# A change to a kernel

A Trainium2 kernel in raw Bass. Each change is traced through the code before it is run; then its result is given, and at the end why.

## The inputs

From the reference program:

~~~python
kernel_name = 'mk_adj_ffn_d2_adj_r2_067f51'
~~~

The reference program's inputs, by name, type and shape:

~~~text
x: float32 [2048, 256]
adj: float32 [2048, 2048]
L0_gnn_W_sa: float32 [256, 256]
L0_gnn_a_sa: float32 [1, 512]
L0_gnn_W_gcnb: float32 [256, 256]
L0_gnn_b_gcnb: float32 [256]
L0_gnn_Wa: float32 [1, 512]
L0_gnn_ba: float32 [1]
L0_gnn_Wb: float32 [1, 512]
L0_gnn_bb: float32 [1]
L0_ffn_gate_w: float32 [256, 8]
L0_ffn_gate_b: float32 [8]
L0_ffn_w1: float32 [8, 256, 1024]
L0_ffn_b1: float32 [8, 1024]
L0_ffn_w2: float32 [8, 1024, 256]
L0_ffn_b2: float32 [8, 256]
L1_gnn_W: float32 [4, 64, 64]
L1_gnn_V: float32 [4, 2, 64, 1]
L1_gnn_enc_bn_gamma: float32 [256]
L1_gnn_enc_bn_beta: float32 [256]
L1_gnn_enc_mlp_W: float32 [256, 256]
L1_gnn_enc_mlp_b: float32 [256]
L1_gnn_enc_mlp_bn_gamma: float32 [256]
L1_gnn_enc_mlp_bn_beta: float32 [256]
L1_gnn_dec_mlp_W: float32 [256, 256]
L1_gnn_dec_mlp_b: float32 [256]
L1_gnn_dec_mlp_bn_gamma: float32 [256]
L1_gnn_dec_mlp_bn_beta: float32 [256]
L1_ffn_Wg: float32 [256, 8]
L1_ffn_bg: float32 [8]
L1_ffn_W1: float32 [8, 256, 1024]
L1_ffn_b1: float32 [8, 1024]
L1_ffn_W2: float32 [8, 1024, 256]
L1_ffn_b2: float32 [8, 256]
~~~

## The kernel

This version passes the check below. Parts that the changes do not touch are left out, as marked.

~~~python
from contextlib import ExitStack
import concourse.bass as bass
from concourse import mybir
F32 = mybir.dt.float32
BF16 = mybir.dt.bfloat16
F32R = mybir.dt.float32r
I32 = mybir.dt.int32
U32 = mybir.dt.uint32
ALU = mybir.AluOpType
ACT = mybir.ActivationFunctionType
AX_X = mybir.AxisListType.X
P = 128
N = 2048
NT = N // P
D = 256
KC = D // P
E = 8
F = 1024
FT = F // P
TOP = 2
BLK = 256
BT = BLK // P
NB = (TOP * N + E * (BLK - 1)) // BLK
ST = NB * BT
# ... lines 25 to 28 left out
ds = bass.ds
# ... lines 30 to 33 left out
class Shared:
    pass
class Chain:
    def __init__(self, eng, sem):
        self.eng, self.sem, self.count = eng, sem, 0
    def did(self, ins):
        ins.then_inc(self.sem, 1)
        self.count += 1
    def settle(self):
        self.eng.wait_ge(self.sem, self.count)
    def link(self, ins):
        self.did(ins)
        self.settle()
# ... lines 47 to 51 left out
def layer_norm_vector(k, dve, chain, var_ready, std_ready, tile_ready, x_ready=None):
# ... lines 53 to 60 left out
    chain.settle()
    v.tensor_scalar(k.ln_var[:], k.ln_mv[:, :, 1], LN_EPS, None, ALU.add).then_inc(var_ready, 1)
    dve.wait_ge(std_ready, 1)
    chain.link(v.reciprocal(k.ln_rstd[:], k.ln_std[:]))
    rstd_of(chain, v, k.ln_rstd[:], k.ln_var[:], k.ln_tmp[:], None)
    for n in range(NT):
        v.tensor_scalar(k.xn[:, n, :], k.x[:, n, :], k.ln_mv[:, n, 0:1], k.ln_rstd[:, n:n + 1],
                        ALU.subtract, ALU.mult).then_inc(tile_ready, 1)
# ... lines 69 to 75 stand in the diff
            pe.wait_ge(pair_sb, q - 1)
        for c in range(KC):
            for t in range(2):
# ... lines 79 to 84 stand in the diff
        k.nc.scalar.activation(k.xnT[:, :, q * 2 * P:(q + 1) * 2 * P],
                               ps[:, q % 2, :].rearrange("p (c t) -> p c t", c=KC), ACT.Copy).then_inc(pair_sb, 1)
def phase_load(k, I):
    nc = k.nc
    RING = 4
    with ExitStack() as ctx:
        adj_rows = ctx.enter_context(nc.sbuf_tensor("adj_rows", [P, RING, N], F32))
        vec_rows = ctx.enter_context(nc.sbuf_tensor("vec_rows", [VEC_ROWS, P], F32))
# ... lines 93 to 99 left out
        ps_xn = ctx.enter_context(nc.psum_tensor("ps_xn_a", [P, 2, 512], F32))
# ... lines 101 to 105 left out
        vec_ps, vec_sb, b1_sb, b1_out = k.sem("vec_ps"), k.sem("vec_sb"), k.sem("b1_sb"), k.sem("b1_out")
        dve_done, var_ready, std_ready = k.sem("dve_done_a"), k.sem("var_a"), k.sem("std_a")
        tile_ready, pair_ps, pair_sb = k.sem("tile_a"), k.sem("pair_ps_a"), k.sem("pair_sb_a")
# ... lines 109 to 123 left out
        with nc.Block() as block:
            @block.sync
            def _(sp):
                for q in range(4):
                    sp.dma_start(k.x[:, 4 * q:4 * q + 4, :], xv[:, 4 * q:4 * q + 4, :]).then_inc(x_in[q], 16)
                def load(i, u, first):
                    if not first:
                        sp.wait_ge(adj_ps, (i - RING + 1) * GR)
                    sp.dma_start(adj_rows[:, u, :], I["adj"][ds(i * P, P), :]).then_inc(adj_in[u], 16)
# ... lines 133 to 137 left out
                sp.wait_ge(b1_sb, 2)
                sp.dma_start(k.b1_dram, b1_cols[:]).then_inc(b1_out, 16)
                sp.wait_ge(b1_out, 16)
            @block.gpsimd
            def _(pool):
# ... lines 143 to 150 left out
                g.iota(iota_i[:], pattern=[[1, P]], base=0, channel_multiplier=0).then_inc(consts, 1)
                g.iota(lane_i[:], pattern=[[1, 1]], base=1, channel_multiplier=1).then_inc(consts, 1)
                g.iota(tile_i[:], pattern=[[1, TOP * NT]], base=0, channel_multiplier=0).then_inc(consts, 1)
                g.iota(spare_i[:], pattern=[[P, ST]], base=TOP * N + 1, channel_multiplier=1).then_inc(consts, 1)
                pool.wait_ge(consts, 8)
                g.tensor_copy(k.iota[:], iota_i[:]).then_inc(consts, 1)
                g.tensor_copy(k.lane_id[:], lane_i[:]).then_inc(consts, 1)
                g.tensor_copy(k.tile_id[:].rearrange("p c n -> p (c n)"), tile_i[:]).then_inc(consts, 1)
                g.tensor_copy(k.spare[:], spare_i[:]).then_inc(consts, 1)
            @block.scalar
            def _(act):
# ... lines 162 to 164 left out
                act.dma_start(b1_rows[:, 0, :], I["L0_ffn_b1"].rearrange("e (m p) -> (e m) p", p=P)).then_inc(rows_in, 16)
                act.dma_start(b1_rows[:, 1, :], I["L1_ffn_b1"].rearrange("e (m p) -> (e m) p", p=P)).then_inc(rows_in, 16)
# ... lines 167 to 172 left out
                for l in range(2):
                    nc.scalar.activation(b1_cols[:, l, :], ps_vec[:, 128 + 64 * l:192 + 64 * l], ACT.Copy).then_inc(b1_sb, 1)
# ... lines 175 to 206 left out
            def _(dve):
                chain = Chain(dve, dve_done)
                layer_norm_vector(k, dve, chain, var_ready, std_ready, tile_ready, x_in)
                with dve.Fori(0, NT) as i:
                    for g in (1, 3):
                        dve.wait_ge(adj_ps, i * GR + g + 1)
                        nc.vector.tensor_copy(k.adjT[:, 4 * g:4 * g + 4, ds(i * P, P)],
                                              ps_adj[:, g, :].rearrange("p (j t) -> p j t", j=4)).then_inc(adj_sb_dve, 1)
# ... lines 215 to 219 left out
def phase_gnn0(k, I):
    nc = k.nc
    HALF = NT // 2
# ... lines 223 to 225 left out
    with ExitStack() as ctx:
        def sb(name, shape, dt=F32):
            return ctx.enter_context(nc.sbuf_tensor(name, shape, dt))
# ... lines 229 to 251 left out
        with ExitStack() as pctx, nc.Block() as block:
# ... lines 253 to 256 left out
            def _(dve):
# ... lines 258 to 275 left out
                for n in range(NT):
# ... lines 277 to 280 left out
                    v.tensor_tensor(conv_lo[:, n, :], ps_c[:, n % 2, 0:W], conv_hi[:, n, :].bitcast(F32), ALU.subtract).then_inc(proj_sb, 1)
# ... lines 282 to 302 left out
            def _(act):
                for n in range(NT):
                    act.wait_ge(proj_ps, n + 1)
                    nc.scalar.activation(hA[:, n, 0:D], ps_h[:, n % 2, 0:D], ACT.Copy).then_inc(proj_h, 1)
                for q in range(4):
                    act.wait_ge(left_ps, q + 1)
                    nc.scalar.activation(s_left[:, q * 512:(q + 1) * 512], ps_left[:, q, :], ACT.Copy).then_inc(left_sb, 1)
        with ExitStack() as pctx, nc.Block() as block:
            ps = pctx.enter_context(nc.psum_tensor("ps_half", [P, HALF, 512], F32))
# ... lines 312 to 336 left out
            AHEAD = RING - 1
            @block.scalar
            def _(act):
# ... lines 340 to 355 left out
                for half in range(2):
                    for j in range(NT):
# ... lines 358 to 362 left out
                        if NT - 1 - AHEAD <= j:
                            step = j - (NT - 1 - AHEAD)
# ... lines 365 to 378 left out
            def _(dve):
                v = nc.vector
                def leaky(half, j):
# ... lines 382 to 384 left out
                    v.scalar_tensor_tensor(out=ebuf[:, j % RING, :], in0=zbuf[:, j % 2, :], scalar=0.01,
                                           in1=zbuf[:, j % 2, :], op0=ALU.mult, op1=ALU.max).then_inc(leaky_ready, 1)
                def mask_edge(half, j):
                    dve.wait_ge(exp_ready, half * NT + j + 1)
                    v.tensor_tensor(ebuf[:, j % RING, :], ebuf[:, j % RING, :], k.adjT[:, j, half * HW_:(half + 1) * HW_],
                                    ALU.mult).then_inc(edge_ready, 1)
                def conv_out(half):
                    for i in range(HALF):
                        dve.wait_ge(conv_ps, half * HALF + i + 1)
                        v.tensor_tensor(b[:, i, :], ps[:, i, 0:D], k.b_gcnb[:], ALU.add)
                        v.tensor_tensor(gate[:, i, :], ps[:, i, D:W], small[:, half * HALF + i, 1:3], ALU.add).then_inc(conv_sb, 1)
# ... lines 396 to 398 left out
                def half_end(half):
                    dve.wait_ge(gate_ready, half + 1)
                    v.tensor_scalar(gate[:], gate[:], 0.5, 0.5, ALU.mult, ALU.add).then_inc(half_chain, 1)
                    dve.wait_ge(edge_used, (half + 1) * NT)
                    v.tensor_scalar(inv[:], ps[:, :, D:D + 1].rearrange("p i o -> p (i o)"), 1e-5, None, ALU.add).then_inc(half_chain, 1)
# ... lines 404 to 406 left out
                    v.tensor_tensor(inv[:], inv[:], gate[:, :, 0], ALU.mult).then_inc(half_chain, 1)
                    dve.wait_ge(half_chain, half * 4 + 4)
                    for i in range(HALF):
                        if half:
                            dve.wait_ge(x_done, (half - 1) * HALF + i + 1)
                        v.tensor_scalar(a[:, i, :], ps[:, i, 0:D], inv[:, i:i + 1], None, ALU.mult).then_inc(att_sb, 1)
                    for i in range(HALF):
                        dve.wait_ge(att_sb, HALF + half * HALF + i + 1)
                        v.scalar_tensor_tensor(out=a[:, i, :], in0=b[:, i, :], scalar=gate[:, i, 1:2], in1=a[:, i, :],
                                               op0=ALU.mult, op1=ALU.add).then_inc(mix_ready, 1)
                    for i in range(HALF):
                        dve.wait_ge(sig_ready, half * HALF + i + 1)
                        v.tensor_scalar(a[:, i, :], a[:, i, :], 0.5, 0.5, ALU.mult, ALU.add).then_inc(sum_ready, 1)
# ... lines 420 to 429 left out
            def _(pool):
                for n in range(NT):
                    pool.wait_ge(sum_ready, n + 1)
                    nc.gpsimd.tensor_tensor(k.x[:, n, :], k.x[:, n, :], a[:, n % HALF, :], ALU.add).then_inc(x_done, 1)
def block_norm(k, name):
    nc = k.nc
    with ExitStack() as ctx, nc.Block() as block:
        ps_xn = ctx.enter_context(nc.psum_tensor("ps_xn_" + name, [P, 2, 512], F32))
        dve_done, var_ready, std_ready = k.sem("dve_done_" + name), k.sem("var_" + name), k.sem("std_" + name)
        tile_ready, pair_ps, pair_sb = k.sem("tile_" + name), k.sem("pair_ps_" + name), k.sem("pair_sb_" + name)
        @block.vector
        def _(dve):
            layer_norm_vector(k, dve, Chain(dve, dve_done), var_ready, std_ready, tile_ready)
        @block.scalar
        def _(act):
            layer_norm_sqrt(k, act, var_ready, std_ready)
            transpose_xn_scalar(k, act, ps_xn, pair_ps, pair_sb)
# ... lines 447 to 453 stand in the diff
        def sb(nm, shape, dt=F32):
            return ctx.enter_context(nc.sbuf_tensor(f"{nm}_{name}", shape, dt))
        prob = sb("prob", [P, NT, E])
        stat = sb("stat", [P, NT])
        top = sb("top", [P, NT, E])
        top_i = sb("top_i", [P, NT, E], U32)
        pick = sb("pick", [P, NT, TOP])
        hot = sb("hot", [P, TOP, NT, E])
        both = sb("both", [P, NT, E])
        ahead = sb("ahead", [P, 2, NT, E])
        total = sb("total", [P, NT, E])
        blocks = sb("blocks", [P, E])
        ends = sb("ends", [P, 2, E])
# ... lines 467 to 474 stand in the diff
        holder, token_f, wrap = sb("holder", [P, ST]), sb("token_f", [P, ST]), sb("wrap", [P, ST])
        ps_i = ctx.enter_context(nc.psum_tensor("ps_i" + name, [P, 512], F32))
        expert_f = sb("expert_f", [P, NB])
        ps_l = ctx.enter_context(nc.psum_tensor("ps_l" + name, [P, 512], F32))
        ps_c = ctx.enter_context(nc.psum_tensor("ps_c" + name, [P, 2, 512], F32))
# ... lines 480 to 506 stand in the diff
                    act.wait_ge(diff_ready, 1)
                    nc.scalar.activation(k.pair_w[:, :, 1], k.pair_w[:, :, 1], ACT.Exp).then_inc(diff_exp, 1)
# ... lines 509 to 514 stand in the diff
                over_e = lambda t: t.rearrange("p (n o) -> p n o", o=1).to_broadcast([P, NT, E])
                link(v.tensor_tensor(prob[:], ps_l[:, 0:NT * E].rearrange("p (n e) -> p n e", e=E),
                                     k.gate_b[:, layer, :].rearrange("p (o e) -> p o e", o=1).to_broadcast([P, NT, E]), ALU.add))
                link(v.tensor_reduce(stat[:], prob[:], AX_X, ALU.max))
                v.tensor_tensor(prob[:], prob[:], over_e(stat[:]), ALU.subtract).then_inc(shifted, 1)
                dve.wait_ge(exped, 1)
                link(v.tensor_reduce(stat[:], prob[:], AX_X, ALU.add))
                link(v.reciprocal(stat[:], stat[:]))
# ... lines 523 to 535 left out
                if layer == 0:
                    v.tensor_tensor(k.pair_w[:, :, 1], top[:, :, 1], top[:, :, 0], ALU.subtract).then_inc(diff_ready, 1)
# ... lines 538 to 553 left out
                    side = 1 - side
                link(v.tensor_scalar(expert_f[:, 0:E], k.iota[:, 0:E], float(BLK), None, ALU.mult))
                link(v.tensor_tensor(cmp8[:], ahead[:, side, NT - 1, :].rearrange("p (e o) -> p e o", o=1).to_broadcast([P, E, E]),
                                     expert_f[:, 0:E].rearrange("p (o b) -> p o b", o=1).to_broadcast([P, E, E]), ALU.is_gt))
                link(v.tensor_reduce(blocks[:], cmp8[:], AX_X, ALU.add))
                link(v.tensor_copy(ends[:, 0], blocks[:]))
                es = 0
                for sh in (1, 2, 4):
# ... lines 562 to 567 stand in the diff
                link(v.tensor_tensor(total[:], total[:], blocks[:].rearrange("p (o e) -> p o e", o=1).to_broadcast([P, NT, E]), ALU.add))
                link(v.tensor_tensor(total[:], total[:], ps_c[:, 0, 0:NT * E].rearrange("p (n e) -> p n e", e=E), ALU.add))
# ... lines 570 to 594 stand in the diff
                link(v.tensor_scalar(wrap[:], holder[:], 0.0, None, ALU.is_equal))
                link(v.tensor_tensor(wrap[:], wrap[:], k.spare[:], ALU.mult))
                chain.did(v.scalar_tensor_tensor(out=k.row_of[:], in0=wrap[:], scalar=-1.0, in1=holder[:], op0=ALU.add, op1=ALU.add))
                link(v.tensor_scalar(token_f[:], holder[:], -1.0, 0.0, ALU.add, ALU.max))
# ... lines 599 to 614 stand in the diff
    PAIRS = FT // 2
# ... lines 616 to 627 stand in the diff
        hid = sb("hid", [P, FT, BLK])
        hid_hi, hid_lo = sb("hid_hi", [P, FT, BLK], F32R), sb("hid_lo", [P, FT, BLK], F32R)
        res = sb("res", [P, 2, BT, D])
        ps_t = ctx.enter_context(nc.psum_tensor("ps_t" + name, [P, 512], F32))
# ... lines 632 to 671 stand in the diff
                    pe.wait_ge(rows_in[u], 16 * BT * (past + 1))
                    if one:
                        pe.wait_ge(rows_split, b)
                    for c in range(KC):
                        for s in range(BT):
                            ins = nc.tensor.transpose(ps_t[:, c * BLK + s * P:c * BLK + (s + 1) * P],
                                                      rows[:, u, s, c * P:(c + 1) * P], k.ident[:])
                    ins.then_inc(turned, 1)
                def products(b, u, past, one, more):
                    pe.wait_ge(rows_split, b + 1)
                    for m in range(FT):
                        if m % HC == 0:
                            pe.wait_ge(w1_split, b * 2 + m // HC + 1)
                        if one and m % 2 == 0:
                            pe.wait_ge(hid_full, (b - 1) * FT + m + 2)
# ... lines 687 to 694 left out
                    for m in range(FT):
                        if m % HC == 0:
                            pe.wait_ge(w2_split, b * 2 + m // HC + 1)
                        if m % 2 == 0:
                            pe.wait_ge(hid_split, b * PAIRS + m // 2 + 1)
                        for s in range(BT):
                            if one and m == 0:
                                pe.wait_ge(y_sb, (b - 1) * BT + s + 1)
# ... lines 703 to 715 left out
            def _(act):
                def high_w1(b, u, past, one):
                    act.wait_ge(w1_in[u], 32 * (past + 1))
                    for h in range(2):
# ... lines 720 to 722 left out
                        nc.scalar.activation(w1_hi[:, :, chunk], w1_sb[:, u, :, chunk], ACT.Copy).then_inc(w1_high, 1)
                def high_w2(b, u, past, h, one):
                    act.wait_ge(w2_in[u], 32 * (past + 1))
# ... lines 726 to 728 left out
                    nc.scalar.activation(w2_hi[:, chunk, :], w2_sb[:, u, chunk, :], ACT.Copy).then_inc(w2_high, 1)
# ... lines 730 to 734 left out
                def step(b, u, past, one, two, more=True):
                    for m in range(FT):
                        if m % 2 == 0:
                            act.wait_ge(hid_ps, b * PAIRS + m // 2 + 1)
                            if one:
                                act.wait_ge(hid_split, (b - 1) * PAIRS + m // 2 + 1)
                        nc.scalar.activation(hid[:, m, :], ps_h[:, m, :], ACT.Relu, bias=b1_sb[:, u, m:m + 1]).then_inc(hid_full, 1)
                        if m == 3:
                            high_w2(b, u, past, 1, one)
                    if more:
                        high_rows(b + 1, 1 - u, one)
                        high_w1(b + 1, 1 - u, past + u, True)
                        high_w2(b + 1, 1 - u, past + u, 0, True)
# ... lines 748 to 757 left out
            def _(dve):
                v = nc.vector
                def low_rows(b, u):
                    dve.wait_ge(rows_high, b + 1)
                    hi, lo = (t[:, u].rearrange("p c t -> p (c t)") for t in (rows_hi, rows_lo))
                    v.tensor_tensor(lo, ps_t[:], hi.bitcast(F32), ALU.subtract).then_inc(rows_split, 1)
                def low_w1(b, u, past):
                    for h in range(2):
                        dve.wait_ge(w1_high, b * 2 + h + 1)
                        chunk = slice(h * HC * P, (h + 1) * HC * P)
                        v.tensor_tensor(w1_lo[:, :, chunk], w1_sb[:, u, :, chunk], w1_hi[:, :, chunk].bitcast(F32),
                                        ALU.subtract).then_inc(w1_split, 1)
                def low_w2(b, u, h):
                    dve.wait_ge(w2_high, b * 2 + h + 1)
                    chunk = slice(h * HC, (h + 1) * HC)
                    v.tensor_tensor(w2_lo[:, chunk, :], w2_sb[:, u, chunk, :], w2_hi[:, chunk, :].bitcast(F32),
                                    ALU.subtract).then_inc(w2_split, 1)
                def step(b, u, past, one, two, more=True):
                    for q in range(PAIRS):
                        pair = slice(2 * q, 2 * q + 2)
                        dve.wait_ge(hid_full, b * FT + 2 * q + 2)
# ... lines 779 to 782 left out
                        v.tensor_tensor(hid_lo[:, pair, :], hid[:, pair, :], hid_hi[:, pair, :].bitcast(F32),
                                        ALU.subtract).then_inc(hid_split, 1)
# ... lines 785 to 790 left out
                    dve.wait_ge(w2_in[u], 32 * (past + 1))
                    dve.wait_ge(y_ps, b * 2 + 2)
                    if two:
                        dve.wait_ge(res_out[u], 16 * BT * past)
                    for s in range(BT):
                        v.tensor_tensor(res[:, u, s, :], ps_y[:, s, 0:D], b2_sb[:, u, :], ALU.add).then_inc(y_sb, 1)
# ... lines 797 to 806 left out
            def _(pool):
                def pick_tokens(b, u, two):
                    if two:
                        pool.wait_ge(turned, b - 1)
                    nc.gpsimd.tensor_copy(token_now[:, u, :], k.token_of[:, ds(b * BT, BT)]).then_inc(picked, 1)
# ... lines 812 to 815 left out
                def step(b, u, past, two, left=3):
                    pool.wait_ge(picked, b + (3 if left >= 2 else 1 + left))
                    if two:
                        pool.wait_ge(res_out[u], 16 * BT * past)
                    nc.gpsimd.tensor_copy(row_now[:, u, :], k.row_of[:, ds(b * BT, BT)]).then_inc(rows_picked, 1)
# ... lines 821 to 823 left out
                    pool.wait_ge(y_sb, (b + 1) * BT)
# ... lines 825 to 844 left out
def phase_combine(k, layer, out=None):
# ... lines 846 to 852 left out
        results = k.results[0:TOP * N, :].rearrange("(c n p) d -> p c n d", c=TOP, p=P)
        @block.scalar
        def _(act):
            for q in range(NT // FOUR):
                if q >= RING:
                    act.wait_ge(added, TOP * FOUR * (q - RING + 1))
                for c in range(TOP):
                    act.dma_start(got[:, q % RING, c], results[:, c, FOUR * q:FOUR * q + FOUR, :]).then_inc(fetched[q % RING], 16)
        @block.vector
        def _(dve):
            for q in range(NT // FOUR):
                dve.wait_ge(fetched[q % RING], 16 * TOP * (q // RING + 1))
                for c in range(TOP):
                    for t in range(FOUR):
                        n = FOUR * q + t
                        if c:
                            dve.wait_ge(added, TOP * FOUR * q + t + 1)
                        nc.vector.scalar_tensor_tensor(out=k.x[:, n, :], in0=got[:, q % RING, c, t, :], scalar=k.pair_w[:, n, c:c + 1],
                                                       in1=k.x[:, n, :], op0=ALU.mult, op1=ALU.add).then_inc(added, 1)
# ... lines 872 to 874 left out
            def _(sp):
                for q in range(4):
                    sp.wait_ge(added, TOP * 4 * (q + 1))
                    sp.dma_start(ov[:, 4 * q:4 * q + 4, :], k.x[:, 4 * q:4 * q + 4, :]).then_inc(stored, 16)
                sp.wait_ge(stored, 64)
def phase_gnn1_project(k, I, g):
    nc = k.nc
    with ExitStack() as ctx, nc.Block() as block:
        def sb(name, shape, dt=F32):
            return ctx.enter_context(nc.sbuf_tensor(name, shape, dt))
# ... lines 885 to 901 left out
        def _(sp):
            sp.dma_start(head_w[:], I["L1_gnn_W"].rearrange("(c g) d e -> (g d) c e", g=2)).then_inc(w_in, 16)
            for half in range(2):
                sp.dma_start(head_v[half * DH:(half + 1) * DH].rearrange("p c s e -> p c (s e)"),
                             I["L1_gnn_V"].rearrange("(c g) s e o -> g c (s e o)", g=2)[half:half + 1].to_broadcast([DH, KC, 2 * DH])).then_inc(w_in, 16)
            sp.dma_start(mlp_rows[:, 0], I["L1_gnn_enc_mlp_W"].rearrange("(c p) n -> p c n", p=P)).then_inc(w_in, 16)
            sp.dma_start(mlp_rows[:, 1], I["L1_gnn_dec_mlp_W"].rearrange("(c p) n -> p c n", p=P)).then_inc(w_in, 16)
            sp.dma_start(k.x_dram, k.x[:]).then_inc(x_away, 16)
            sp.wait_ge(x_away, 16)
        @block.gpsimd
        def _(pool):
            nc.gpsimd.memset(f1w[:], 0.0).then_inc(zeroed, 1)
            nc.gpsimd.memset(own_w[:], 0.0).then_inc(zeroed, 1)
            nc.gpsimd.memset(g.near[:, :, DH:2 * DH], 1.0).then_inc(ones_ready, 1)
            pool.wait_ge(ones_ready, 1)
# ... lines 917 to 968 left out
        def _(act):
            s = nc.scalar
            for l in range(2):
                act.wait_ge(turned, l + 1)
                s.activation(g.mlp_wT[:, l].rearrange("p c n -> p (c n)"), ps_w[:, 0, :], ACT.Copy).then_inc(turned_sb, 1)
            act.wait_ge(turned, 3)
            s.activation(g.head_wT[:].rearrange("p c n -> p (c n)"), ps_w[:, 1, 0:KC * P], ACT.Copy).then_inc(turned_sb, 1)
            for h in range(H):
                for q in range(4):
                    act.wait_ge(f1_ps, 4 * h + q + 1)
                    s.activation(g.f1[:, h, q * 512:(q + 1) * 512], ps_f[:, q, :], ACT.Copy).then_inc(f1_sb, 1)
def phase_attend(k, g, name, first):
# ... lines 981 to 990 left out
    with ExitStack() as ctx, nc.Block() as block:
        ps = ctx.enter_context(nc.psum_tensor("ps_att_" + name, [P, 2, N], F32))
# ... lines 993 to 997 left out
        def _(sp):
            with sp.Fori(0, H // 2) as hp:
                for q in range(2):
                    for j in KEPT:
                        m = nth_kept(q, j)
                        if first:
                            sp.wait_ge(edge_ready, hp * (2 * NT) + (q * NT + j + 1))
                            sp.dma_start(k.kept_dram[ds(hp * (2 * M) + m, 1)].rearrange("o p t -> p (o t)"), g.kept[:, m % 2, :]).then_inc(kept_moved[m % 2], 16)
                        else:
                            sp.wait_ge(kept_free, hp * (2 * M) + (m + 1))
                            sp.dma_start(g.kept[:, m % 2, :], k.kept_dram[ds(hp * (2 * M) + m, 1)].rearrange("o p t -> p (o t)")).then_inc(kept_moved[m % 2], 16)
            for u in range(2):
                sp.wait_ge(kept_moved[u], 16 * H * M // 2)
# ... lines 1011 to 1030 left out
        def _(pool):
            with pool.Fori(0, H // 2) as hp:
                for i, (q, j) in enumerate(steps):
                    qq, jj = steps[i - g.RING]
                    wrap = 1 if i < g.RING else 0
                    if jj in computed:
                        pool.wait_ge(edge_free, hp * (2 * C) + (nth(qq, jj) - wrap * 2 * C + 1 + g.RING))
                    else:
                        pool.wait_ge(kept_free, hp * (2 * M) + (nth_kept(qq, jj) - wrap * 2 * M + 1 + 2))
                    nc.gpsimd.tensor_copy(g.near[:, j % g.RING, 0:DH], k.xn[:, j, ds((hp * 2 + q) * DH, DH)]).then_inc(near_ready, 1)
# ... lines 1041 to 1066 left out
        def _(dve):
# ... lines 1068 to 1071 left out
            def copy_out(hp, q):
# ... lines 1073 to 1077 left out
                else:
                    chunks = lambda t, odd: t.rearrange("p (a b t) -> p a b t", b=2, t=512)[:, :, odd, :]
                    for odd in range(2):
                        ins = v.tensor_tensor(chunks(k.xnT[rows, hp, :], odd), chunks(ps[odd * DH:(odd + 1) * DH, q, :], odd),
# ... lines 1082 to 1117 left out
def phase_mlp(k, g, name, layer, pre_gamma, bias, gamma):
# ... lines 1119 to 1121 left out
    with ExitStack() as ctx, nc.Block() as block:
        stats = ctx.enter_context(nc.sbuf_tensor("stats_" + name, [P, KC, N // CH, 6], F32))
        mv = ctx.enter_context(nc.sbuf_tensor("mv_" + name, [P, KC, 2], F32))
        var = ctx.enter_context(nc.sbuf_tensor("var_" + name, [P, KC], F32))
        std = ctx.enter_context(nc.sbuf_tensor("std_" + name, [P, KC], F32))
# ... lines 1127 to 1129 left out
        ps = ctx.enter_context(nc.psum_tensor("ps_mlp_" + name, [P, KC, N], F32))
        dve_done, var_ready, std_ready = k.sem("dve_done_" + name), k.sem("var_" + name), k.sem("std_" + name)
# ... lines 1132 to 1135 left out
        past = len(pieces) if pre_elu else 0
# ... lines 1137 to 1140 left out
            def _(sp):
                sp.dma_start(k.x[:], k.x_dram).then_inc(x_back, 16)
                sp.wait_ge(x_back, 16)
        @block.vector
        def _(dve):
# ... lines 1146 to 1179 left out
            else:
# ... lines 1181 to 1183 left out
                for q, c in pieces:
                    x = part(k.xnT, q, c)
                    v.tensor_scalar(x, x, scale[:, c:c + 1], shift[:, c:c + 1], ALU.mult, ALU.add).then_inc(x_ready, 1)
# ... lines 1187 to 1195 left out
            for i in range(len(pieces)):
# ... lines 1197 to 1200 left out
                dve.wait_ge(neg_exp, past + i + 1)
# ... lines 1202 to 1213 left out
        def _(act):
# ... lines 1215 to 1219 left out
            else:
                act.wait_ge(var_ready, 1)
                s.activation(std[:], var[:], ACT.Sqrt).then_inc(std_ready, 1)
            def add_bias(i):
                q, c = pieces[i]
                act.wait_ge(mlp_ps, i + 1)
                s.activation(part(high, q, c), part(ps, q, c), ACT.Identity, bias=k.vec[:, bias + c:bias + c + 1]).then_inc(biased, 1)
            add_bias(0)
            for i, (q, c) in enumerate(pieces):
                if i + 1 < len(pieces):
                    add_bias(i + 1)
                act.wait_ge(neg_ready, past + i + 1)
                s.activation(part(low, q, c), part(low, q, c), ACT.Exp).then_inc(neg_exp, 1)
            act.wait_ge(var_ready, 1 if pre_elu else 2)
            s.activation(std[:], var[:], ACT.Sqrt).then_inc(std_ready, 1)
        @block.gpsimd
        def _(pool):
            for i, (q, c) in enumerate(pieces):
                pool.wait_ge(upper_ready, i + 1)
                y = part(high, q, c)
                nc.gpsimd.tensor_tensor(y, y, part(k.xnT, q, c), ALU.add).then_inc(sum_ready, 1)
        @block.tensor
        def _(pe):
            for q, c in pieces:
                pe.wait_ge(x_ready, KC * (q + 1))
                for kc in range(KC):
                    ins = nc.tensor.matmul(part(ps, q, c), g.mlp_wT[:, layer, kc, c * P:(c + 1) * P], part(k.xnT, q, kc),
                                           start=(kc == 0), stop=(kc == KC - 1))
                ins.then_inc(mlp_ps, 1)
def phase_back(k, g):
    nc = k.nc
    with ExitStack() as ctx, nc.Block() as block:
        ps = ctx.enter_context(nc.psum_tensor("ps_back", [P, 4, 512], F32))
        back_ps, back_sb = k.sem("back_ps"), k.sem("back_sb")
        @block.tensor
        def _(pe):
            for n in range(NT):
                if n >= 4:
                    pe.wait_ge(back_sb, n - 3)
                for c in range(KC):
                    ins = nc.tensor.matmul(ps[:, n % 4, c * P:(c + 1) * P], k.xnT[:, c, n * P:(n + 1) * P], g.head_wT[:, c, :],
                                           start=True, stop=True)
                ins.then_inc(back_ps, 1)
        @block.scalar
        def _(act):
            for n in range(NT):
                act.wait_ge(back_ps, n + 1)
                nc.scalar.activation(k.xn[:, n, :], ps[:, n % 4, 0:D], ACT.Copy).then_inc(back_sb, 1)
def phase_residual(k):
    nc = k.nc
    with ExitStack() as ctx, nc.Block() as block:
        ps = ctx.enter_context(nc.psum_tensor("ps_res", [P, 4, 512], F32))
        res_ps, res_sb = k.sem("res_ps"), k.sem("res_sb")
        @block.tensor
        def _(pe):
            for n in range(NT):
                if n >= 4:
                    pe.wait_ge(res_sb, n - 3)
                for c in range(KC):
                    ins = nc.tensor.transpose(ps[:, n % 4, c * P:(c + 1) * P], k.xnT[:, c, n * P:(n + 1) * P], k.ident[:])
                ins.then_inc(res_ps, 1)
        @block.vector
        def _(dve):
            for n in range(NT):
                dve.wait_ge(res_ps, n + 1)
                nc.vector.tensor_tensor(k.x[:, n, :], k.x[:, n, :], ps[:, n % 4, 0:D], ALU.add).then_inc(res_sb, 1)
def gnn1(k, I):
    nc = k.nc
    with ExitStack() as ctx:
        def sb(name, shape, dt=F32):
            return ctx.enter_context(nc.sbuf_tensor(name, shape, dt))
# ... lines 1291 to 1310 left out
def build(nc, I, out, stop=99):
    with ExitStack() as ctx:
        def sb(name, shape, dt=F32):
            return ctx.enter_context(nc.sbuf_tensor(name, shape, dt))
# ... lines 1315 to 1323 left out
        k.sem = new_sem
        k.xn_dram = nc.dram_tensor("xn_dram", [N, D], F32).ap()
        k.results = nc.dram_tensor("results", [TOP * N + NB * BLK, D], F32).ap()
        k.b1_dram = nc.dram_tensor("b1_dram", [P, 2, E * FT], F32).ap()
        k.x = sb("x", [P, NT, D])
        k.xn = sb("xn", [P, NT, D])
        k.xnT = sb("xnT", [P, KC, N])
        k.adjT = sb("adjT", [P, NT, N], BF16)
        k.ident, k.ones, k.before = sb("ident", [P, P]), sb("ones", [P, P]), sb("before", [P, P])
        k.iota = sb("iota", [P, P])
        k.lane_id, k.tile_id, k.spare = sb("lane_id", [P, 1]), sb("tile_id", [P, TOP, NT]), sb("spare", [P, ST])
        k.vec = sb("vec", [P, VEC_ROWS])
        k.gate_w, k.gate_b = sb("gate_w", [P, 2, KC, E]), sb("gate_b", [P, 2, E])
        k.ln_stats, k.ln_mv = sb("ln_stats", [P, NT, 6]), sb("ln_mv", [P, NT, 2])
        k.ln_var, k.ln_std, k.ln_rstd, k.ln_tmp = (sb(n, [P, NT]) for n in ("ln_var", "ln_std", "ln_rstd", "ln_tmp"))
        k.pair_w = sb("pair_w", [P, NT, TOP])
# ... lines 1340 to 1345 stand in the diff
            k.b_gcnb = gctx.enter_context(nc.sbuf_tensor("b_gcnb", [P, D], F32))
            k.type_bias = gctx.enter_context(nc.sbuf_tensor("type_bias", [P, 2], F32))
            phase_load(k, I)
# ... lines 1349 to 1358 stand in the diff
        if stop > 5:
# ... lines 1360 to 1368 stand in the diff
          "L1_gnn_enc_bn_gamma", "L1_gnn_enc_bn_beta", "L1_gnn_enc_mlp_W", "L1_gnn_enc_mlp_b", "L1_gnn_enc_mlp_bn_gamma",
          "L1_gnn_enc_mlp_bn_beta", "L1_gnn_dec_mlp_W", "L1_gnn_dec_mlp_b", "L1_gnn_dec_mlp_bn_gamma", "L1_gnn_dec_mlp_bn_beta",
          "L1_ffn_Wg", "L1_ffn_bg", "L1_ffn_W1", "L1_ffn_b1", "L1_ffn_W2", "L1_ffn_b2"]
def kernel(**inputs):
    import numpy as np
    import concourse.bacc as bacc
    from concourse.bass_utils import run_bass_kernel_spmd
# ... lines 1376 to 1385 left out
~~~

## The check

Each version is built for the chip and then run in the instruction-level simulator with its race detector on. The run must end, and the outputs must be finite and agree with the reference within bounds. A version can fail by a data race, a semaphore race, a deadlock, NaN or inf, wrong values, a read of memory that it has not written, or a refusal by the build. The simulator fills memory that was never written with NaN and refuses most reads of bytes that still belong to an earlier tile. The race detector takes semaphore waits and drains, with what follows from them, as order. Queue order serves between TensorE's matmuls and transposes, except in the row-tile case below; on another engine it does not order a compute instruction's write after an earlier compute instruction's read, whatever the distance. It also counts as data races, when nothing orders them, two engines on one PSUM bank and 32-partition quadrant, reads included; two matmuls from different row tiles of one tiling mode into one bank and quadrant; and two Pool instructions in which different Q7 cores both read or both write the same 16 partitions, the cores being counted from each operand's start partition. A wait on an engine's compute instruction covers its earlier compute instructions. Most reads of SBUF or PSUM bytes last written under another tensor's name are refused, padding included.

## Change 1, to the kernel above

~~~diff
--- before.py
+++ after.py
@@ -69,7 +69,7 @@
 def layer_norm_sqrt(k, act, var_ready, std_ready):
     act.wait_ge(var_ready, 1)
     k.nc.scalar.activation(k.ln_std[:], k.ln_var[:], ACT.Sqrt).then_inc(std_ready, 1)
-def transpose_xn_tensor(k, pe, ps, tile_ready, pair_ps, pair_sb):
+def transpose_xn_tensor(k, pe, ps, tile_ready, pair_ps, pair_sb, use=None):
     for q in range(NT // 2):
         pe.wait_ge(tile_ready, 2 * q + 2)
         if q >= 2:
@@ -79,6 +79,8 @@
                 ins = k.nc.tensor.transpose(ps[:, q % 2, c * 2 * P + t * P:c * 2 * P + (t + 1) * P],
                                             k.xn[:, 2 * q + t, c * P:(c + 1) * P], k.ident[:])
         ins.then_inc(pair_ps, 1)
+        if use is not None and q:
+            use(q - 1)
 def transpose_xn_scalar(k, act, ps, pair_ps, pair_sb):
     for q in range(NT // 2):
         act.wait_ge(pair_ps, q + 1)
@@ -447,7 +449,32 @@
         @block.tensor
         def _(pe):
             transpose_xn_tensor(k, pe, ps_xn, tile_ready, pair_ps, pair_sb)
-def phase_route(k, layer):
+def expert_weights(k, layer, I):
+    name = f"x{layer}"
+    w = Shared()
+    w.first, w.second, w.b2 = ((I["L0_ffn_w1"], I["L0_ffn_w2"], I["L0_ffn_b2"]) if layer == 0 else
+                               (I["L1_ffn_W1"], I["L1_ffn_W2"], I["L1_ffn_b2"]))
+    w.layer = layer
+    w.w1_sb = k.xn[:].rearrange("p (u c m) d -> p u c (m d)", u=2, c=KC)
+    w.w2_sb = k.xnT[:].rearrange("p u (m d) -> p u m d", d=D)
+    w.w1_in = [k.sem(f"w1_in{u}_{name}") for u in range(2)]
+    w.w2_in = [k.sem(f"w2_in{u}_{name}") for u in range(2)]
+    return w
+def load_expert(k, w, sp, b, u, before_w1=None, before_b1=None, before_w2=None, before_b2=None):
+    e = sp.value_load(k.expert[0:1, ds(b, 1)], min_val=0, max_val=E - 1)
+    if before_w1:
+        sp.wait_ge(*before_w1)
+    sp.dma_start(w.w1_sb[:, u], w.first[ds(e, 1)].rearrange("o (c p) f -> p (o c) f", p=P)).then_inc(w.w1_in[u], 16)
+    if before_b1:
+        sp.wait_ge(*before_b1)
+    sp.dma_start(k.b1_sb[:, u, :], k.b1_dram[:, w.layer, ds(e * FT, FT)]).then_inc(w.w1_in[u], 16)
+    if before_w2:
+        sp.wait_ge(*before_w2)
+    sp.dma_start(w.w2_sb[:, u], w.second[ds(e, 1)].rearrange("o (m p) d -> p (o m) d", p=P)).then_inc(w.w2_in[u], 16)
+    if before_b2:
+        sp.wait_ge(*before_b2)
+    sp.dma_start(k.b2_sb[:, u, :], w.b2[ds(e, 1), :].to_broadcast([P, D])).then_inc(w.w2_in[u], 16)
+def phase_route(k, layer, w):
     nc = k.nc
     name = f"r{layer}"
     with ExitStack() as ctx:
@@ -467,8 +494,7 @@
         cmp8 = sb("cmp8", [P, E, E])
         cmpb = sb("cmpb", [P, NB, E])
         slot_f, place = sb("slot_f", [P, TOP, NT]), sb("place", [P, TOP, NT])
-        step_f = sb("step_f", [P, ST + 1])
-        reach = sb("reach", [P, TOP, NT, ST + 1])
+        tile = sb("tile", [P, TOP, NT])
         at_tile = sb("at_tile", [P, TOP, NT, ST])
         tile_hot = sb("tile_hot", [P, TOP, NT, 2, ST], BF16)
         lane_hot = sb("lane_hot", [P, TOP, NT, P], BF16)
@@ -480,27 +506,38 @@
         logit_ps, shifted, exped = k.sem("logit_ps_" + name), k.sem("shifted_" + name), k.sem("exped_" + name)
         hot_ready, count_ps, diff_ready, diff_exp = (k.sem(s + name) for s in ("hot_", "count_ps_", "diff_", "diff_exp_"))
         dve_done, lanes_ready, holder_ps = k.sem("dve_done_" + name), k.sem("lanes_" + name), k.sem("holder_ps_" + name)
-        xn_out = k.sem("xn_out_" + name)
+        xn_out, at_tile_ready, tile_hot_ready, expert_ready = (k.sem(s + name) for s in ("xn_out_", "at_tile_", "tile_hot_", "expert_"))
+        ln_done, var_ready, std_ready = k.sem("ln_done_" + name), k.sem("var_" + name), k.sem("std_" + name)
+        tile_ready, pair_ps, pair_sb = k.sem("tile_" + name), k.sem("pair_ps_" + name), k.sem("pair_sb_" + name)
+        ps_xn = ctx.enter_context(nc.psum_tensor("ps_xn_" + name, [P, 2, 512], F32))
         flat = lambda t: t.rearrange("p n e -> p (n e)")
+        over = lambda t, n: t.rearrange("p c (n o) -> p c n o", o=1).to_broadcast([P, TOP, NT, n])
         with nc.Block() as block:
             @block.tensor
             def _(pe):
-                for n in range(NT):
-                    for c in range(KC):
-                        ins = nc.tensor.matmul(ps_l[:, n * E:(n + 1) * E], k.xnT[:, c, n * P:(n + 1) * P],
-                                               k.gate_w[:, layer, c, :], start=(c == 0), stop=(c == KC - 1))
-                ins.then_inc(logit_ps, 1)
+                def logits(q):
+                    pe.wait_ge(pair_sb, q + 1)
+                    for n in (2 * q, 2 * q + 1):
+                        for c in range(KC):
+                            ins = nc.tensor.matmul(ps_l[:, n * E:(n + 1) * E], k.xnT[:, c, n * P:(n + 1) * P],
+                                                   k.gate_w[:, layer, c, :], start=(c == 0), stop=(c == KC - 1))
+                    return ins
+                transpose_xn_tensor(k, pe, ps_xn, tile_ready, pair_ps, pair_sb, logits)
+                logits(NT // 2 - 1).then_inc(logit_ps, 1)
                 pe.wait_ge(hot_ready, 1)
                 nc.tensor.matmul(ps_c[:, 0, 0:NT * E], k.before[:], flat(both[:]), start=True, stop=True)
                 nc.tensor.matmul(ps_c[:, 1, 0:NT * E], k.ones[:], flat(both[:]), start=True, stop=True).then_inc(count_ps, 1)
                 for c in range(TOP):
                     pe.wait_ge(lanes_ready, c + 1)
+                    pe.wait_ge(tile_hot_ready, 1)
                     for n in range(NT):
                         ins = nc.tensor.matmul(ps_i[:, 0:2 * ST], lane_hot[:, c, n, :], tile_hot[:, c, n].rearrange("p h t -> p (h t)"),
                                                start=(c == 0 and n == 0), stop=(c == TOP - 1 and n == NT - 1))
                 ins.then_inc(holder_ps, 1)
             @block.scalar
             def _(act):
+                layer_norm_sqrt(k, act, var_ready, std_ready)
+                transpose_xn_scalar(k, act, ps_xn, pair_ps, pair_sb)
                 act.wait_ge(shifted, 1)
                 nc.scalar.activation(flat(prob[:]), flat(prob[:]), ACT.Exp).then_inc(exped, 1)
                 if layer == 0:
@@ -509,6 +546,7 @@
             @block.vector
             def _(dve):
                 v = nc.vector
+                layer_norm_vector(k, dve, Chain(dve, ln_done), var_ready, std_ready, tile_ready)
                 chain = Chain(dve, dve_done)
                 link = chain.link
                 dve.wait_ge(logit_ps, 1)
@@ -562,6 +600,11 @@
                     chain.did(v.tensor_copy(ends[:, 1 - es, 0:sh], ends[:, es, 0:sh]))
                     link(v.tensor_tensor(ends[:, 1 - es, sh:E], ends[:, es, sh:E], ends[:, es, 0:E - sh], ALU.add))
                     es = 1 - es
+                link(v.tensor_tensor(cmpb[:], k.iota[:, 0:NB].rearrange("p (b o) -> p b o", o=1).to_broadcast([P, NB, E]),
+                                     ends[:, es].rearrange("p (o e) -> p o e", o=1).to_broadcast([P, NB, E]), ALU.is_ge))
+                link(v.tensor_reduce(expert_f[:], cmpb[:], AX_X, ALU.add))
+                link(v.tensor_scalar(expert_f[:], expert_f[:], float(E - 1), None, ALU.min))
+                v.tensor_copy(k.expert[:], expert_f[:]).then_inc(expert_ready, 1)
                 link(v.tensor_tensor(blocks[:], ends[:, es], blocks[:], ALU.subtract))
                 link(v.tensor_scalar(blocks[:], blocks[:], float(BLK), None, ALU.mult))
                 link(v.tensor_tensor(total[:], ahead[:, side], total[:], ALU.subtract))
@@ -570,25 +613,19 @@
                 for c in range(TOP):
                     link(v.tensor_tensor(hot[:, c], hot[:, c], total[:], ALU.mult))
                     link(v.tensor_reduce(slot_f[:, c, :], hot[:, c], AX_X, ALU.add))
-                chain.did(v.tensor_scalar(step_f[:], k.iota[:, 0:ST + 1], float(P), None, ALU.mult))
+                link(v.tensor_scalar(tile[:], slot_f[:], 1.0 / P, -(P - 1) / (2.0 * P), ALU.mult, ALU.add))
+                link(v.tensor_scalar(tile[:], tile[:], float(2 ** 23), None, ALU.add))
+                link(v.tensor_scalar(tile[:], tile[:], -float(2 ** 23), None, ALU.add))
+                chain.did(v.scalar_tensor_tensor(out=place[:], in0=tile[:], scalar=-float(P), in1=slot_f[:], op0=ALU.mult, op1=ALU.add))
+                v.tensor_tensor(at_tile[:], over(tile[:], ST),
+                                k.iota[:, 0:ST].rearrange("p (c n t) -> p c n t", c=1, n=1).to_broadcast([P, TOP, NT, ST]),
+                                ALU.is_equal).then_inc(at_tile_ready, 1)
+                dve.wait_ge(at_tile_ready, 1)
+                chain.did(v.tensor_scalar(tile_hot[:, :, :, 0, :], at_tile[:], k.lane_id[:, 0:1], None, ALU.mult))
                 chain.settle()
-                over = lambda t, n: t.rearrange("p c (n o) -> p c n o", o=1).to_broadcast([P, TOP, NT, n])
-                link(v.tensor_tensor(reach[:], over(slot_f[:], ST + 1),
-                                     step_f[:].rearrange("p (c n t) -> p c n t", c=1, n=1).to_broadcast([P, TOP, NT, ST + 1]), ALU.is_ge))
-                chain.did(v.tensor_tensor(at_tile[:], reach[:, :, :, 0:ST], reach[:, :, :, 1:ST + 1], ALU.subtract))
-                link(v.tensor_reduce(place[:], reach[:], AX_X, ALU.add))
-                chain.did(v.tensor_scalar(tile_hot[:, :, :, 0, :], at_tile[:], k.lane_id[:, 0:1], None, ALU.mult))
-                chain.did(v.tensor_tensor(tile_hot[:, :, :, 1, :], at_tile[:], over(k.tile_id[:], ST), ALU.mult))
-                link(v.tensor_scalar(place[:], place[:], -float(P), float(P), ALU.mult, ALU.add))
-                link(v.tensor_tensor(place[:], place[:], slot_f[:], ALU.add))
                 for c in range(TOP):
                     v.tensor_tensor(lane_hot[:, c], place[:, c, :].rearrange("p (n o) -> p n o", o=1).to_broadcast([P, NT, P]),
                                     k.iota[:].rearrange("p (o t) -> p o t", o=1).to_broadcast([P, NT, P]), ALU.is_equal).then_inc(lanes_ready, 1)
-                link(v.tensor_tensor(cmpb[:], k.iota[:, 0:NB].rearrange("p (b o) -> p b o", o=1).to_broadcast([P, NB, E]),
-                                     ends[:, es].rearrange("p (o e) -> p o e", o=1).to_broadcast([P, NB, E]), ALU.is_ge))
-                link(v.tensor_reduce(expert_f[:], cmpb[:], AX_X, ALU.add))
-                link(v.tensor_scalar(expert_f[:], expert_f[:], float(E - 1), None, ALU.min))
-                link(v.tensor_copy(k.expert[:], expert_f[:]))
                 dve.wait_ge(holder_ps, 1)
                 link(v.tensor_copy(token_f[:], ps_i[:, 0:ST]))
                 link(v.scalar_tensor_tensor(out=holder[:], in0=ps_i[:, ST:2 * ST], scalar=float(P), in1=token_f[:], op0=ALU.mult, op1=ALU.add))
@@ -599,16 +636,27 @@
                 link(v.tensor_scalar(wrap[:], token_f[:], float(N), -float(N), ALU.is_ge, ALU.mult))
                 link(v.tensor_tensor(token_f[:], token_f[:], wrap[:], ALU.add))
                 link(v.tensor_copy(k.token_of[:], token_f[:]))
+            @block.gpsimd
+            def _(pool):
+                pool.wait_ge(at_tile_ready, 1)
+                nc.gpsimd.tensor_tensor(tile_hot[:, :, :, 1, :], at_tile[:], over(k.tile_id[:], ST), ALU.mult).then_inc(tile_hot_ready, 1)
             @block.sync
             def _(sp):
-                sp.dma_start(k.xn_dram.rearrange("(n p) d -> p n d", p=P), k.xn[:]).then_inc(xn_out, 16)
-                sp.wait_ge(xn_out, 16)
+                xd = k.xn_dram.rearrange("(n p) d -> p n d", p=P)
+                for q in range(4):
+                    sp.wait_ge(tile_ready, 4 * q + 4)
+                    sp.dma_start(xd[:, 4 * q:4 * q + 4, :], k.xn[:, 4 * q:4 * q + 4, :]).then_inc(xn_out, 16)
+                sp.wait_ge(xn_out, 64)
+                sp.wait_ge(logit_ps, 1)
+                sp.wait_ge(expert_ready, 1)
+                for b in range(2):
+                    load_expert(k, w, sp, b, b)
 def split_products(nc, out, w_parts, x_parts, start, stop):
     (w_hi, w_lo), (x_hi, x_lo) = w_parts, x_parts
     nc.tensor.matmul(out, w_hi, x_hi, start=start, stop=False)
     nc.tensor.matmul(out, w_hi, x_lo, start=False, stop=False)
     return nc.tensor.matmul(out, w_lo, x_hi, start=False, stop=stop)
-def phase_experts(k, layer, w1, w2, b2):
+def phase_experts(k, layer, w):
     nc = k.nc
     name = f"x{layer}"
     HC = FT // 2
@@ -616,12 +664,9 @@
     with ExitStack() as ctx:
         def sb(nm, shape, dt=F32):
             return ctx.enter_context(nc.sbuf_tensor(f"{nm}_{name}", shape, dt))
-        w1_sb = k.xn[:].rearrange("p (u c m) d -> p u c (m d)", u=2, c=KC)
-        w2_sb = k.xnT[:].rearrange("p u (m d) -> p u m d", d=D)
+        w1_sb, w2_sb, w1_in, w2_in, b1_sb, b2_sb = w.w1_sb, w.w2_sb, w.w1_in, w.w2_in, k.b1_sb, k.b2_sb
         w1_hi, w1_lo = sb("w1_hi", [P, KC, F], F32R), sb("w1_lo", [P, KC, F], F32R)
         w2_hi, w2_lo = sb("w2_hi", [P, FT, D], F32R), sb("w2_lo", [P, FT, D], F32R)
-        b1_sb = sb("b1", [P, 2, FT])
-        b2_sb = sb("b2", [P, 2, D])
         rows = sb("rows", [P, 2, BT, D])
         token_now, row_now = sb("token_now", [P, 2, BT], I32), sb("row_now", [P, 2, BT], I32)
         rows_hi, rows_lo = sb("rows_hi", [P, 2, KC, BLK], F32R), sb("rows_lo", [P, 2, KC, BLK], F32R)
@@ -632,40 +677,21 @@
         ps_h = ctx.enter_context(nc.psum_tensor("ps_h" + name, [P, FT, BLK], F32))
         ps_y = ctx.enter_context(nc.psum_tensor("ps_y" + name, [P, BT, 512], F32))
         rows_in = [k.sem(f"rows_in{u}_{name}") for u in range(2)]
-        w1_in = [k.sem(f"w1_in{u}_{name}") for u in range(2)]
-        w2_in = [k.sem(f"w2_in{u}_{name}") for u in range(2)]
         res_out = [k.sem(f"res_out{u}_{name}") for u in range(2)]
         turned, rows_high, rows_split = (k.sem(s + name) for s in ("turned_", "rows_high_", "rows_split_"))
         w1_high, w1_split, w2_high, w2_split = (k.sem(s + name) for s in ("w1_high_", "w1_split_", "w2_high_", "w2_split_"))
         hid_ps, hid_full, hid_high, hid_split = (k.sem(s + name) for s in ("hid_ps_", "hid_full_", "hid_high_", "hid_split_"))
         y_ps, y_sb = k.sem("y_ps_" + name), k.sem("y_sb_" + name)
         picked, rows_picked = k.sem("picked_" + name), k.sem("rows_picked_" + name)
-        def run(step, eng):
-            step(0, 0, 0, False, False)
-            step(1, 1, 0, True, False)
-            with eng.Fori(1, NB // 2) as g:
-                step(g * 2, 0, g, True, True)
-                step(g * 2 + 1, 1, g, True, True)
-            if NB % 2:
-                step(NB - 1, 0, NB // 2, True, True)
         with nc.Block() as block:
             @block.sync
             def _(sp):
-                def step(b, u, past, one, two):
-                    e = sp.value_load(k.expert[0:1, ds(b, 1)], min_val=0, max_val=E - 1)
-                    if two:
-                        sp.wait_ge(w1_split, (b - 1) * 2)
-                    sp.dma_start(w1_sb[:, u], w1[ds(e, 1)].rearrange("o (c p) f -> p (o c) f", p=P)).then_inc(w1_in[u], 16)
-                    if two:
-                        sp.wait_ge(hid_full, (b - 1) * FT)
-                    sp.dma_start(b1_sb[:, u, :], k.b1_dram[:, layer, ds(e * FT, FT)]).then_inc(w1_in[u], 16)
-                    if two:
-                        sp.wait_ge(w2_split, (b - 1) * 2)
-                    sp.dma_start(w2_sb[:, u], w2[ds(e, 1)].rearrange("o (m p) d -> p (o m) d", p=P)).then_inc(w2_in[u], 16)
-                    if two:
-                        sp.wait_ge(y_sb, (b - 1) * BT)
-                    sp.dma_start(b2_sb[:, u, :], b2[ds(e, 1), :].to_broadcast([P, D])).then_inc(w2_in[u], 16)
-                run(step, sp)
+                def step(b, u):
+                    load_expert(k, w, sp, b, u, (w1_split, (b - 1) * 2), (hid_full, (b - 1) * FT), (w2_split, (b - 1) * 2), (y_sb, (b - 1) * BT))
+                with sp.Fori(1, NB // 2) as g:
+                    step(g * 2, 0)
+                    step(g * 2 + 1, 1)
+                step(NB - 1, 0)
             @block.tensor
             def _(pe):
                 def turn(b, u, past, one):
@@ -1340,6 +1366,7 @@
         k.token_of = sb("token_of", [P, ST], I32)
         k.row_of = sb("row_of", [P, ST], I32)
         k.expert = sb("expert", [P, NB], I32)
+        k.b1_sb, k.b2_sb = sb("b1_sb", [P, 2, FT]), sb("b2_sb", [P, 2, D])
         with ExitStack() as gctx:
             k.w_cat = gctx.enter_context(nc.sbuf_tensor("w_cat", [P, KC, 2 * D + 6], F32))
             k.a_sa = gctx.enter_context(nc.sbuf_tensor("a_sa", [P, 2 * D], F32))
@@ -1349,10 +1376,10 @@
             if stop > 1:
                 phase_gnn0(k, I)
         if stop > 2:
-            block_norm(k, "n1")
-            phase_route(k, 0)
+            weights = expert_weights(k, 0, I)
+            phase_route(k, 0, weights)
         if stop > 3:
-            phase_experts(k, 0, I["L0_ffn_w1"], I["L0_ffn_w2"], I["L0_ffn_b2"])
+            phase_experts(k, 0, weights)
         if stop > 4:
             phase_combine(k, 0)
             clear_sems()
@@ -1360,9 +1387,9 @@
             block_norm(k, "n2")
             gnn1(k, I)
         if stop > 6:
-            block_norm(k, "n3")
-            phase_route(k, 1)
-            phase_experts(k, 1, I["L1_ffn_W1"], I["L1_ffn_W2"], I["L1_ffn_b2"])
+            weights = expert_weights(k, 1, I)
+            phase_route(k, 1, weights)
+            phase_experts(k, 1, weights)
             phase_combine(k, 1, out)
 INPUTS = ["x", "adj", "L0_gnn_W_sa", "L0_gnn_a_sa", "L0_gnn_W_gcnb", "L0_gnn_b_gcnb", "L0_gnn_Wa", "L0_gnn_ba", "L0_gnn_Wb", "L0_gnn_bb",
           "L0_ffn_gate_w", "L0_ffn_gate_b", "L0_ffn_w1", "L0_ffn_b1", "L0_ffn_w2", "L0_ffn_b2", "L1_gnn_W", "L1_gnn_V",
~~~

### Trace

**Step 1. Hunks in order.**
- `transpose_xn_tensor` gains `use`, called with `q - 1` after each pair's transposes except the first's.
- `block_norm` is followed by new `expert_weights` and `load_expert`: views over `k.xn`, `k.xnT`, semaphores `w1_in`, `w2_in`.
- `phase_route` drops `step_f` and `reach`, adds `tile` [P, 2, 16].
- New semaphores and `ps_xn` (2 banks). PE, ACT and DVE run the layer norm inside the route block.
- `k.expert` is computed earlier and signalled by `expert_ready`.
- Slot-to-tile arithmetic is rewritten: scale, add 2^23, subtract 2^23.
- Pool writes half 1 of `tile_hot`; SP stores `xn` in quarters and loads the experts of blocks 0 and 1.
- `phase_experts` takes `w`; SP starts at block 2. `k.b1_sb` and `k.b2_sb` become permanent. `build` drops two `block_norm` calls.

**Step 2. PE/ACT hand-over.** Does the callback deadlock? At q=0 PE waits `tile_ready >= 2`, transposes, increments `pair_ps`. At q=1 it transposes into bank 1, then `logits(0)` waits `pair_sb >= 1`, which ACT gives after `pair_ps >= 1`. At q=7: `pair_sb >= 6`, transposes, then `logits(6)` waits 7. After the loop `logits(7)` waits 8 and carries `logit_ps`. Every wait is for a copy whose transposes are already issued. The ACT order is sqrt, eight copies, then `shifted`; this is consistent.

**Step 3. PSUM.** `ps_i` 1, `ps_l` 1, `ps_c` 2, `ps_xn` 2: six banks of eight. ACT reads `ps_xn` bank q%2 while PE writes the other; PE returns to a bank only after `pair_sb >= q - 1`. `ps_l` accumulates one two-matmul group at a time, so a later start clearing the bank's bits harms no open group, as the Trainium skill's PSUM page describes it. DVE reads `ps_l` after `logit_ps`.

**Step 4. Weight DMA over `k.xn` and `k.xnT`.** `xn` readers are the transposes and four stores; `xnT` readers are the logits. SP waits `xn_out >= 64` (4 × 16), `logit_ps >= 1`, the last PE instruction of that work, and `expert_ready`. The final logits wait for `pair_sb = 8`, covering ACT's writes. The loads are therefore ordered. `value_load` reads `k.expert` only after `expert_ready`.

**Step 5. Expert counts.** NB = (4096 + 2040)//256 = 23. Route loads b=0 and b=1, giving each `w1_in[u]` 32. The loop runs g=1..10 for b=2..21, then `step(22, 0)`. At b=2 the waits are `w1_split >= 2`, `hid_full >= 8`, `w2_split >= 2`, `y_sb >= 2`, the same values as the removed `two` branch. ACT's `32 * (past + 1)` still matches.

**Step 6. Expert block on DVE.** `expert_f[:, 0:E]` was read by the linked `cmp8` comparison before it is overwritten. `ends[:, es]` is settled by the loop's link. `cmpb` and `expert_f` are linked at each stage and not rewritten afterwards.

**Step 7. Pool against DVE on `tile_hot`.** Pool writes `[:, :, :, 1, :]` and DVE `[:, :, :, 0, :]`, which are disjoint. Pool waits `at_tile_ready`, and PE waits `tile_hot_ready >= 1` plus `lanes_ready`, which follows the settled half 0. All Pool operands are SBUF, on the same partitions.

**Step 8. The rounding.** Is `tile` still floor(slot/128)? Formerly `reach[t] = slot >= 128t`, so `at_tile` marked t = floor and `place = slot - 128t`. Now, with slot = 128t + r:

`tile = slot/128 - 127/256 = t + (2r - 127)/256`.

The fraction lies within ±127/256, so rounding to an integer would give t. Next comes `tensor_scalar(tile, tile, 2**23, None, ALU.add)`, stored as F32 in SBUF.

For t >= 1 the sum is at least 2^23 + 0.504, where the fp32 spacing is 1, so it rounds to 2^23 + t. Middle trip: slot 300, t=2, r=44: 2 - 39/256 gives 2. Correct.

For t = 0 and r <= 63 the sum is below 2^23, where the spacing is 0.5. Slot 0: 8388608 - 0.49609 = 8388607.50391, whose neighbours are 8388607.5 and 8388608.0; it rounds to 8388607.5. Subtracting 2^23 leaves **-0.5**, not 0. Slot 31: -65/256 = -0.2539, nearer -0.5. Slot 32: -63/256 = -0.2461, nearer 0. So slots 0 to 31 receive `tile = -0.5`.

**Step 9. Do such slots occur?** `total` is the expert's block start × 256 plus earlier counts. The definition of `k.before` is left out; whether slots start at 0 or 1, the first nonempty expert starts at block 0. There are 4096 pairs over 8 experts, so some pairs take slots through 31 unless that expert is nearly empty. The fault concerns roughly 32 pairs in each layer.

**Step 10. What follows.** For these pairs `at_tile` compares -0.5 with iota 0..45: no match, an all-zero row. `place = 64 + slot` sets a lane, but its product with a zero `tile_hot` adds nothing. `holder` for slots 0 to 31 stays 0, so `wrap = 1` and `row_of = spare - 1`, a row at or above TOP*N. `token_of` becomes 0. The lost pairs' own rows, below TOP*N in `k.results`, are never scattered to.

`phase_combine` then reads `k.results[0:TOP * N]` in full. In layer 0 nothing printed wrote those rows, so they hold the simulator's NaN fill. `scalar_tensor_tensor` multiplies `got` by `pair_w` and adds to `k.x`.

**Step 11. Remaining places.** `k.b1_sb` and `k.b2_sb` add 64 + 2048 bytes per partition through all phases; the total cannot be formed from the printed lines. `reach` (2·16·47·4 = 6016 bytes) leaves the route. `k.ln_*` are permanent tensors, and the norm is complete within the block.

**Step 12. Weighing.** Synchronisation and bank use close. The 2^23 rounding is deterministic and loses the first slots of tile 0. The visible form depends on the unwritten result rows: NaN by the fill, ahead of merely wrong finite values or an explicit refusal of an unwritten read. The forecast is NaN in the layer 0 combine.

Verdict before the run: it produces NaN or inf (chance of passing: 5 in 100).

### Result

The version produced NaN or inf.

~~~text
NonfiniteError: results has 3840 nan elements, 2.9296875%
~~~

## Trying a fix

Step 8 found the fault. The 3840 NaN elements of `results` are 15 rows of D = 256; 2.9296875% makes the read 131072 elements. They are rows never scattered. The rounding constant must keep sums below it at spacing 1, in both `2 ** 23` lines.

~~~diff
--- before.py
+++ after.py
@@ -615,6 +615,6 @@
                     link(v.tensor_reduce(slot_f[:, c, :], hot[:, c], AX_X, ALU.add))
                 link(v.tensor_scalar(tile[:], slot_f[:], 1.0 / P, -(P - 1) / (2.0 * P), ALU.mult, ALU.add))
-                link(v.tensor_scalar(tile[:], tile[:], float(2 ** 23), None, ALU.add))
-                link(v.tensor_scalar(tile[:], tile[:], -float(2 ** 23), None, ALU.add))
+                link(v.tensor_scalar(tile[:], tile[:], float(3 * 2 ** 22), None, ALU.add))
+                link(v.tensor_scalar(tile[:], tile[:], -float(3 * 2 ** 22), None, ALU.add))
                 chain.did(v.scalar_tensor_tensor(out=place[:], in0=tile[:], scalar=-float(P), in1=slot_f[:], op0=ALU.mult, op1=ALU.add))
                 v.tensor_tensor(at_tile[:], over(tile[:], ST),
~~~

With 12582912 every sum lies between 2^23 and 2^24, where fp32 spacing is 1. Fractions within 127/256 never tie, so slots 0 to 31 give 0 and all other tiles stay exact. Instruction counts, waits and memory are unchanged. The remaining risk is a fault in the later phases or in layer 1, which the NaN stop hid; the layer 1 route repeats the synchronisation that layer 0 already ran. Chance of passing: 92 in 100.

The patched version passed the check.

The run confirms that keeping the sum in the binade of spacing 1 restores the routing in the simulator, and that no second fault stood behind the NaN in this check; the patched version was not run on a chip. The patch cures the fault. It gives up no overlap and no part of the change. No other printed line rounds by a large constant, so no other place needs mending.

## Why change 1 failed

The rule is that adding and subtracting a constant is sure to round to the nearest whole number only where every sum stays in a binade of spacing 1; below 2^23 some inputs, such as slots 32 to 63 here, still come out right. It follows from fp32 arithmetic, which the Trainium skill's VectorE page gives as that engine's compute format. Before the change `reach` compared `slot_f` with `step_f` by `is_ge`, with no rounding. A chip would be harmed: the unwritten rows would hold stale data (not run).

The trace in hindsight. Step 8 decided it, by testing slots 0, 31 and 32 on either side of the rounding boundary; step 10 holds too on the rows never scattered to. The failing run settles the doubt in step 12 between NaN and wrong finite values, and the one in step 9 whether such slots are occupied. Step 9 lacked the left-out definition of `k.before` and argued for both cases, so whether the first slot is 0 or 1 stays open, without effect on the outcome. The message does not name the layer; layer 0 is likely, since its combine is the first to read `results`. The pass of the patched version bears out steps 2 to 7, which found the waits and banks in order, as far as this check reaches.

To carry over. When floor or rounding is done by adding and subtracting a large fp32 constant, work the smallest inputs by hand: a negative input drops a sum with 2^23 into the binade of spacing 0.5, while 3·2^22 keeps spacing 1 on both sides.
